# A change to a kernel

A Trainium2 kernel in raw Bass. Each change is traced through the code before it is run; then its result is given, and at the end why.

## The inputs

From the reference program:

~~~python
kernel_name = 'mk_macaron_d1_jaxref_r8_b676f5'
~~~

The reference program's inputs, by name, type and shape:

~~~text
L0_attn_x: float32 [8, 1024, 128]
L0_attn_W_q: float32 [512, 128]
L0_attn_W_k: float32 [512, 128]
L0_attn_W_v: float32 [128, 128]
L0_attn_W_alpha_w: float32 [512, 128]
L0_attn_W_alpha_b: float32 [512]
L0_attn_W_o: float32 [128, 128]
L0_ffn_q_node_w: float32 [15, 128]
L0_ffn_q_node_b: float32 [15]
L0_ffn_q_w1: float32 [16, 128, 64]
L0_ffn_q_b1: float32 [16, 64]
L0_ffn_q_w2: float32 [16, 64, 128]
L0_ffn_q_b2: float32 [16, 128]
L0_ffn_k_node_w: float32 [15, 128]
L0_ffn_k_node_b: float32 [15]
L0_ffn_k_w1: float32 [16, 128, 64]
L0_ffn_k_b1: float32 [16, 64]
L0_ffn_k_w2: float32 [16, 64, 128]
L0_ffn_k_b2: float32 [16, 128]
L0_ffn_v_node_w: float32 [15, 128]
L0_ffn_v_node_b: float32 [15]
L0_ffn_v_w1: float32 [16, 128, 64]
L0_ffn_v_b1: float32 [16, 64]
L0_ffn_v_w2: float32 [16, 64, 128]
L0_ffn_v_b2: float32 [16, 128]
~~~

## The kernel

This version passes the check below. Parts that the changes do not touch are left out, as marked.

~~~python
from contextlib import ExitStack
import concourse.bass as bass
from concourse import mybir
P = 128
D = 128
S = 1024
NB = 8
GB = 4
NG = NB // GB
TB = S // P
NT = GB * TB
NF = 3
NL = 16
FL = NF * NL
HID = 64
NN = NL - 1
SLOTS = -(-(NT + NL - 1) // 4) * 4
QUADS = SLOTS // 4
WCOL = 196
H = 8
DH = 64
HD = H * DH
GH = GB * H
LN_EPS = 1e-5
EPS = 1e-8
ATT_SCALE = 1.0 / float(D) ** 0.5
MIX_SCALE = 1.0 / float(DH) ** 0.5
# ... lines 28 to 34 left out
AX_X = mybir.AxisListType.X
C_ID = 0
C_NEGL = C_ID + P
C_RST = C_NEGL + P
C_THR = C_RST + FL * NT
# ... lines 40 to 42 left out
C_SEL = C_F16 + NF
C_END = C_SEL + GH
class Queue:
    def __init__(self, name, sem):
        self.name, self.sem, self.count, self.items, self.seen = name, sem, 0, [], {}
    def wait(self, *tokens):
        for t in tokens:
            if t is None:
                continue
            if isinstance(t, list):
                self.wait(*t)
                continue
            sem, value = t
            if self.seen.get(sem.name, 0) < value:
                self.seen[sem.name] = value
                self.items.append(lambda e, s=sem, v=value: e.wait_ge(s, v))
    def do(self, fn, *waits):
        self.wait(*waits)
        self.count += 1
        self.items.append(lambda e, f=fn, s=self.sem: f(e).then_inc(s, 1))
        return (self.sem, self.count)
    def quiet(self, fn, *waits):
        self.wait(*waits)
        self.items.append(lambda e, f=fn: f(e))
    def dma(self, fn, flow, *waits):
        self.wait(*waits)
        sem, value = flow.step()
        self.items.append(lambda e, f=fn, s=sem: f(e).then_inc(s, 16))
        return (sem, value)
class Flow:
    def __init__(self, sems):
        self.sems, self.n = sems, 0
    def step(self):
        k = self.n
        self.n += 1
        return self.sems[k % len(self.sems)], 16 * (k // len(self.sems) + 1)
class Slot:
    def __init__(self, ap):
        self.ap, self.free = ap, []
class Ring:
    def __init__(self, slots):
        self.slots, self.n = slots, 0
    def take(self):
        s = self.slots[self.n % len(self.slots)]
        self.n += 1
        return s
def build_kernel(nc, io):
    ctx = ExitStack()
    def sb(name, shape, dt):
        return ctx.enter_context(nc.sbuf_tensor(name, shape, dt))
    def sem(name):
        return ctx.enter_context(nc.semaphore(name))
    def flow(name, n):
        return Flow([sem(f"{name}{i}") for i in range(n)])
    PE = Queue("tensor", sem("s_pe"))
    AC = Queue("scalar", sem("s_act"))
    VE = Queue("vector", sem("s_dve"))
    PO = Queue("gpsimd", sem("s_pool"))
    SP = Queue("sync", sem("s_sp"))
    pairs = [ctx.enter_context(nc.psum_tensor(f"pair{i}", [P, 2, 512], F32)) for i in range(2)]
    singles = [ctx.enter_context(nc.psum_tensor(f"one{i}", [P, 512], F32)) for i in range(4)]
    pair_ring = Ring([Slot(t) for t in pairs])
    bank_ring = Ring([Slot(t) for t in singles])
# ... lines 106 to 112 stand in the diff
    nodew = sb("nodew", [P, NF * NN], F32)
    nodeb = sb("nodeb", [P, NF * NN], F32)
    wq_h = sb("wq_h", [P, 3 * HD], F32R)
    wq_l = sb("wq_l", [P, 3 * HD], F32R)
    wv_h = sb("wv_h", [P, D], F32R)
    wv_l = sb("wv_l", [P, D], F32R)
    wo = sb("wo", [P, D], F32)
    ab_h = sb("ab_h", [1, HD], F32R)
    ab_l = sb("ab_l", [1, HD], F32R)
    one_r = sb("one_r", [1, P], F32R)
    def cc(c, n):
        c = c if c < C_RST else c - FL * NT
        return cst[:, c:c + n]
    ident = cc(C_ID, P)
    X = sb("X", [P, NB * TB, D], F32)
    x_tok = [None] * (NB * TB)
    XH = sb("XH", [P, NT, D], F32)
    xh_free = []
    scr = sb("scr", [P, FL * NT], F32)
    oh = sb("oh", [P, FL * NT], BF16)
    cum = sb("cum", [P, FL * NT], BF16)
    pl = sb("pl", [P, NT * NF, 14], BF16)
# ... lines 135 to 141 stand in the diff
    xq_ring = Ring([Slot(sb(f"xq{i}", [P, 4, D], F32)) for i in range(3)])
    w_ring = Ring([Slot(sb(f"wl{i}", [P, 4, WCOL], F32)) for i in range(3)])
# ... lines 144 to 163 stand in the diff
    wu_free = []
    wu = [sb(f"wu{i}", [2 * GH, S], F32R) for i in range(2)]
    uv_ring = Ring([Slot(sb(f"uv{i}", [P, S], F32)) for i in range(2)])
    yh_ring = Ring([Slot(sb(f"yh{i}", [P, S], F32)) for i in range(1)])
    ysum = Slot(sb("ysum", [P, S], F32))
    seq_slots = [uv_ring.slots[0], uv_ring.slots[1], yh_ring.slots[0], ysum]
# ... lines 170 to 242 stand in the diff
        a = VE.do(lambda e: e.tensor_tensor(w, w, ve, ALU.mult), a)
        a = VE.do(lambda e: e.tensor_scalar(w, w, -0.5, 1.5, ALU.mult, ALU.add), a)
        a = VE.do(lambda e: e.tensor_tensor(r0, r0, w, ALU.mult), a)
        VE.wait(*free)
        for j, i in enumerate(tiles):
            t = VE.do(lambda e, j=j, i=i: e.tensor_scalar(dst[j], X[:, i, :], mv_t[:, j, 0:1], rs_t[:, j:j + 1],
                                                          ALU.subtract, ALU.mult), a)
# ... lines 250 to 277 stand in the diff
            s = VE.do(lambda e, dst=dst, score=score, nbc=nbc: e.tensor_tensor(
                dst, score.ap[:, 0:360].rearrange("p (t n) -> p t n", n=45), nbc, ALU.add), s)
            score.free = [s]
            yield 6.0
        n45 = NT * 45
        a = VE.do(lambda e: e.tensor_scalar(scr[:, 0:n45], scr[:, 0:n45], 0.0, None, ALU.is_ge), s)
        bits = scr[:, 0:n45].rearrange("p (m n) -> p m n", n=NN)
        V = VE.do
        a1 = V(lambda e: e.tensor_copy(pl[:, :, 1], bits[:, :, 0]), a)
# ... lines 287 to 295 left out
            prev = pl[:, :, off:off + 2 * n]
            off += 2 * n
        ohv = oh[:].rearrange("p (f l two i) -> p f l two i", f=NF, two=2, i=NT)
        p4 = prev.rearrange("p (i f) l -> p f l i", f=NF)
        b4 = bits[:, :, 7:15].rearrange("p (i f) l -> p f l i", f=NF)
# ... lines 301 to 310 stand in the diff
        big = scr[:].rearrange("p (c i) -> p c i", i=NT)
        thr = cc(C_THR, NT).unsqueeze(1).to_broadcast([P, FL, NT])
        t = V(lambda e: e.tensor_tensor(big, nn.unsqueeze(2).to_broadcast([P, FL, NT]), thr, ALU.is_gt), t, a)
        t = V(lambda e: e.reduce_sum(m, big, AX_X), t)
        t = V(lambda e: e.tensor_tensor_scan(ci, cc(C_RST16, FL), m, 0.0, ALU.mult, ALU.add), t)
# ... lines 316 to 324 left out
        for f in FORDER:
            bank = bank_ring.take()
            sl_ = slice(f * NL * NT, (f + 1) * NL * NT)
# ... lines 328 to 332 left out
                                                                   ALU.add), r, t)
            bank.free = [r]
            r = V(lambda e, w=w, sl_=sl_: e.tensor_tensor(w, w, oh[:, sl_].rearrange("p (l i) -> p l i", i=NT), ALU.mult), r)
            r = V(lambda e, w=w: e.reduce_sum(posf[:], w.rearrange("p l i -> p i l"), AX_X), r)
            r = V(lambda e, f=f: e.tensor_copy(pos[g][:, f, :], posf[:]), r)
# ... lines 338 to 372 stand in the diff
            x.free = [a]
            xt = xt_ring.take()
            fn = lambda e: e.tensor_copy(xt.ap[:].rearrange("p a b -> p (a b)"), bank.ap[:])
# ... lines 376 to 384 stand in the diff
                                                  start=True, stop=True), tx, tw[j], bank.free)
            xt.free = [a]
            hid = hid_ring.take()
            for j in range(4):
                b1 = w.ap[0:HID, j, HID + D:HID + D + 1]
                if k % 2:
                    b = VE.do(lambda e, j=j, b1=b1: e.tensor_scalar(hid.ap[0:HID, j, :], bank.ap[0:HID, j * P:(j + 1) * P],
                                                                    b1, 0.0, ALU.add, ALU.max), a, hid.free)
                else:
                    b = AC.do(lambda e, j=j, b1=b1: e.activation(hid.ap[0:HID, j, :], bank.ap[0:HID, j * P:(j + 1) * P],
                                                                 ACT.Relu, bias=b1), a, hid.free)
            bank.free = [b]
            st[k] = (hid, b, w, tw)
        def second(k):
            hid, th, w, tw = st.pop(k)
            f, u = todo[k]
            bank = bank_ring.take()
            for j in range(4):
                a = PE.do(lambda e, j=j: e.matmul(bank.ap[:, j * D:(j + 1) * D], hid.ap[:, j, :],
                                                  w.ap[0:HID + 1, j, HID:HID + D], start=True, stop=True), th, bank.free)
            hid.free = [a]
            w.free = [a]
            yo = yo_ring.take()
            fn = lambda e: e.tensor_copy(yo.ap[:].rearrange("p a b -> p (a b)"), bank.ap[:])
            fa = lambda e: e.copy(yo.ap[:].rearrange("p a b -> p (a b)"), bank.ap[:])
            a = AC.do(fa, a, yo.free) if k % 2 else VE.do(fn, a, yo.free)
# ... lines 411 to 553 stand in the diff
                tl = VE.do(lambda e, bank=bank: e.tensor_tensor(mt_l.ap[:], bank.ap[:], mt_h.ap[:].bitcast(F32), ALU.subtract),
# ... lines 555 to 561 stand in the diff
                a = VE.do(lambda e, bank=bank, vd=vd: e.tensor_scalar(vd, bank.ap[:], 0.0, 2.0 * EPS, ALU.is_ge, ALU.mult),
                          a, vt.free)
                a = VE.do(lambda e, bank=bank, vd=vd: e.scalar_tensor_tensor(vd, vd, -EPS, bank.ap[:], ALU.add, ALU.add), a)
                bank.free = [a]
                v_made = a
                yield 4.0
                for j in range(4):
                    r = slice(j * P, (j + 1) * P)
                    i = hb * 4 + j
                    col = slice(b * H, (b + 1) * H)
                    bk = []
                    for n in range(3):
# ... lines 574 to 582 left out
                        if n == 2:
                            PE.do(lambda e, bank=bank: e.matmul(bank.ap[:], one_r[:], ab_h[:], start=False, stop=False))
                            al = PE.do(lambda e, bank=bank: e.matmul(bank.ap[:], one_r[:], ab_l[:], start=False, stop=True))
                        if n == 0:
                            q0 = sp_ring.take()
                            q1 = AC.do(lambda e, bank=bank, q0=q0: e.mul(q0.ap[:], bank.ap[:], MIX_SCALE), a, q0.free)
# ... lines 589 to 600 stand in the diff
                    x = AC.do(lambda e, s=s: e.activation(s.ap[:], s.ap[:], ACT.Ln, bias=1.0), x)
                    x = VE.do(lambda e, s=s, bk=bk: e.scalar_tensor_tensor(s.ap[:], bk[2].ap[:], 0.0, s.ap[:], ALU.max, ALU.add),
                              x)
                    bk[2].free = [x]
# ... lines 605 to 610 left out
        for src, dst, sc in ((tok_a, sa, -1.0), (tok_b, sbb, 1.0)):
# ... lines 612 to 621 left out
        V = VE.do
# ... lines 623 to 636 left out
        VE.wait(*wu_free)
        for w, src in ((wu[0], sa), (wu[1], sbb)):
            h_ = V(lambda e, w=w, src=src: e.tensor_copy(w[0:GH, :], src[:]), a, b_)
            l_ = V(lambda e, w=w, src=src: e.tensor_tensor(w[GH:2 * GH, :], src[:], w[0:GH, :].bitcast(F32), ALU.subtract), h_)
        for s_ in seq_slots:
            s_.free = [l_]
        yield 9.0
        for b in range(GB):
            for h in range(H):
                c = sel[:, b * H + h:b * H + h + 1].to_broadcast([2 * GH, P])
                pu = pair_ring.take()
                pw = pair_ring.take()
                for pp, w in ((pu, wu[1]), (pw, wu[0])):
                    for q in range(2):
                        a = PE.do(lambda e, pp=pp, q=q, c=c, w=w: e.matmul(pp.ap[:, q, :], c, w[:, q * 512:(q + 1) * 512],
                                                                           start=True, stop=True), l_, pp.free)
                    if pp is pu:
                        au = a
                uv = uv_ring.take()
                m = V(lambda e, uv=uv, pu=pu, b=b: e.tensor_tensor(uv.ap[:], pu.ap[:].rearrange("p a b -> p (a b)"),
                                                                  vt.ap[:, b, :], ALU.mult), au, v_made, uv.free)
                pu.free = [m]
                yh = ysum if h == 0 else yh_ring.take()
                n_ = V(lambda e, uv=uv, yh=yh, pw=pw: e.tensor_tensor_scan(
                    yh.ap[:], pw.ap[:].rearrange("p a b -> p (a b)"), uv.ap[:], 0.0, ALU.mult, ALU.add), a, m, yh.free)
                pw.free = [n_]
                uv.free = [n_]
                if h:
                    n_ = V(lambda e, yh=yh: e.tensor_tensor(ysum.ap[:], ysum.ap[:], yh.ap[:], ALU.add), n_)
                    yh.free = [n_]
                yield 3.3
            for q in range(2):
                bank = bank_ring.take()
# ... lines 670 to 673 left out
                t0 = g * NT + b * TB + q * 4
                xv = X[:, t0:t0 + 4, :].rearrange("p a b -> p (a b)")
                t = V(lambda e, xv=xv, bank=bank: e.tensor_tensor(xv, xv, bank.ap[:], ALU.add), a)
                bank.free = [t]
                for j in range(4):
                    x_tok[t0 + j] = [t]
            ysum.free = [a]
        vt.free = [n_]
        wu_free[:] = [a]
    def stream(g):
        for layer in range(2):
            for name, part in (("route", route(g)), ("leaves", leaves(g)), ("attention", attention(g, layer == 1)),
                               ("mixer", mixer(g) if layer == 0 else ())):
                while name in held:
                    yield None
# ... lines 689 to 695 stand in the diff
        r = run[0]
        try:
            cost = next(r[1])
            r[0] = r[0] + cost if cost is not None else run[1][0] + 0.01
        except StopIteration:
            run.remove(r)
    SP.wait(done[-1])
# ... lines 703 to 713 left out
def constants():
# ... lines 715 to 718 left out
    rst = np.ones((FL, NT))
# ... lines 720 to 730 left out
def kernel(**inputs):
# ... lines 732 to 755 left out
    io = {}
    for k, v in arrays.items():
        io[k] = nc.dram_tensor(f"in_{k}", v.shape, mybir.dt.from_np(v.dtype), kind="ExternalInput").ap()
    io["out"] = nc.dram_tensor("out_x", (NB, S, D), F32, kind="ExternalOutput").ap()
# ... lines 760 to 762 left out
~~~

## The check

Each version is built for the chip and then run in the instruction-level simulator with its race detector on. The run must end, and the outputs must be finite and agree with the reference within bounds. A version can fail by a data race, a semaphore race, a deadlock, NaN or inf, wrong values, a read of memory that it has not written, or a refusal by the build. The simulator fills memory that was never written with NaN and refuses most reads of bytes that still belong to an earlier tile.

## Change 1, to the kernel above

~~~diff
--- before.py
+++ after.py
@@ -106,7 +106,6 @@
     xs = {(g, f): nc.dram_tensor(f"xs{g}{f}", [SLOTS * P, D], F32, kind="Internal").ap() for g in range(NG) for f in range(NF)}
     ys = {(g, f): nc.dram_tensor(f"ys{g}{f}", [SLOTS * P, D], F32, kind="Internal").ap() for g in range(NG) for f in range(NF)}
     cst = sb("cst", [P, C_END - FL * NT], F32)
-    rst = sb("rst", [P, FL * NT], BF16)
     negl = sb("negl", [P, P], BF16)
     ones = sb("ones", [P, P], BF16)
     sel = sb("sel", [2 * GH, GH], F32R)
@@ -135,7 +134,7 @@
     stats = sb("stats", [P, TB, 6], F32)
     mv = sb("mv", [P, TB, 2], F32)
     rstd = sb("rstd", [P, 3 * TB], F32)
-    sm = sb("sm", [P, 8, FL], F32)
+    sm = sb("sm", [P, 6, FL], F32)
     posf = sb("posf", [P, NT], F32)
     pos = [sb(f"pos{g}", [P, NF, NT], I32) for g in range(NG)]
     leaf = [sb(f"leaf{g}", [SLOTS, NF], I32) for g in range(NG)]
@@ -144,20 +143,19 @@
     xt_ring = Ring([Slot(sb(f"xt{i}", [P, 4, P], F32)) for i in range(2)])
     hid_ring = Ring([Slot(sb(f"hid{i}", [HID + 1, 4, P], F32)) for i in range(2)])
     yo_ring = Ring([Slot(sb(f"yo{i}", [P, 4, D], F32)) for i in range(2)])
-    raw_ring = Ring([Slot(sb(f"raw{i}", [P, D], F32)) for i in range(6)])
+    raw_ring = Ring([Slot(sb(f"raw{i}", [P, D], F32)) for i in range(5)])
     v_ring = Ring([Slot(sb(f"v{i}", [P, TB, D], F32)) for i in range(2)])
-    qk = {(n, p): Slot(sb(f"{n}{p}", [P, S], F32R)) for n in "qk" for p in "hl"}
-    pr_ring = Ring([Slot(sb(f"pr{i}", [P, S], F32)) for i in range(1)])
+    k_ring = Ring([Slot((sb(f"kh{i}", [P, S], F32R), sb(f"kl{i}", [P, S], F32R))) for i in range(2)])
+    q_ring = Ring([Slot((sb(f"qh{i}", [P, P], F32R), sb(f"ql{i}", [P, P], F32R))) for i in range(2)])
+    pr_ring = Ring([Slot(sb(f"pr{i}", [P, S], F32)) for i in range(2)])
     pt_ring = Ring([Slot(sb(f"pt{i}", [P, 4, P], F32)) for i in range(3)])
     st_ring = Ring([Slot(sb(f"st{i}", [P, 4], F32)) for i in range(4)])
     mt_h = Slot(sb("mt_h", [P, 512], F32R))
     mt_l = Slot(sb("mt_l", [P, 512], F32R))
-    xm = Slot(sb("xm", [P, 4, D], F32))
     m_st = sb("m_st", [P, 4, 6], F32)
     m_mv = sb("m_mv", [P, 4, 2], F32)
     m_rs = sb("m_rs", [P, 12], F32)
-    pr_b = Slot(sb("pr_b", [P, HD], F32))
-    sp_ring = Ring([Slot(sb(f"sp{i}", [P, HD], F32)) for i in range(2)])
+    sp_ring = Ring([Slot(sb(f"sp{i}", [P, HD], F32)) for i in range(3)])
     tok_a = Slot(sb("tok_a", [P, TB, GH], F32))
     tok_b = Slot(sb("tok_b", [P, TB, GH], F32))
     vt = Slot(sb("vt", [P, GB, S], F32))
@@ -170,73 +168,75 @@
     sa, sbb, smx, sl = (s.ap[0:GH] for s in seq_slots)
     f_in = flow("f_in", 1)
     f_const = flow("f_const", 1)
-    f_zero = flow("f_zero", 1)
     f_out = flow("f_out", 1)
     f_xq = flow("f_xq", 3)
     f_w = [flow(f"f_w{j}_", 3) for j in range(4)]
     f_y = flow("f_y", 2)
     f_sc = {(g, f): flow(f"f_sc{g}{f}", 1) for g in range(NG) for f in range(NF)}
-    f_raw = flow("f_raw", 6)
-    f_v = flow("f_v", 2)
+    f_raw = flow("f_raw", 5)
+    f_v = [flow(f"f_v{i}_", 1) for i in range(2)]
     def setup():
-        xq0 = xq_ring.slots[0].ap
-        v0 = v_ring.slots[0].ap.rearrange("p t d -> p (t d)")
-        v1 = v_ring.slots[1].ap.rearrange("p t d -> p (t d)")
-        for c0, n, dst in ((0, C_RST, 0), (C_THR, C_END - C_THR, C_RST)):
-            c = SP.dma(lambda e, c0=c0, n=n, dst=dst: e.dma_start(cst[:, dst:dst + n], io["cst"][:, c0:c0 + n]), f_const)
-        c = SP.dma(lambda e: e.dma_start(nodew[:], io["nodew"]), f_const)
-        c = SP.dma(lambda e: e.dma_start(nodeb[:], io["nodeb"].partition_broadcast(P)), f_const)
+        c = SP.dma(lambda e: e.dma_start(cst[:, 0:C_RST], io["cst"][:, 0:C_RST]), f_const)
+        c = SP.dma(lambda e: e.dma_start(cst[:, C_RST:C_END - FL * NT], io["cst"][:, C_THR:C_END]), f_const)
         xv = io["x"].rearrange("b (t p) d -> p (b t) d", p=P)
         for b in range(NB):
             t = SP.dma(lambda e, b=b: e.dma_start(X[:, b * TB:(b + 1) * TB, :], xv[:, b * TB:(b + 1) * TB, :]), in_flows[b])
             for i in range(TB):
                 x_tok[b * TB + i] = [t]
             if b == 0:
-                c = SP.dma(lambda e: e.dma_start(scr[:], io["cst"][:, C_RST:C_THR]), f_const)
-                c = SP.dma(lambda e: e.dma_start(wo[:], io["wo"]), f_const)
-                c = SP.dma(lambda e: e.dma_start(xq0[:, 0, :], io["wv"]), f_const)
-                c = SP.dma(lambda e: e.dma_start(xq0[0:1, 1:4, :].rearrange("p a b -> p (a b)")[:, 0:384],
-                                                 io["alpha_b"][:, 0:384]), f_const)
-                c = SP.dma(lambda e: e.dma_start(xq_ring.slots[1].ap[0:1, 0, :], io["alpha_b"][:, 384:512]), f_const)
-                c = SP.dma(lambda e: e.dma_start(v0, io["wqka"][:, 0:1024]), f_const)
-                c = SP.dma(lambda e: e.dma_start(v1[:, 0:512], io["wqka"][:, 1024:1536]), f_const)
-        t0 = VE.do(lambda e: e.memset(uv_ring.slots[0].ap[:], 0.0))
+                c = SP.dma(lambda e: e.dma_start(nodew[:], io["nodew"]), f_const)
+                c = SP.dma(lambda e: e.dma_start(nodeb[:], io["nodeb"].partition_broadcast(P)), f_const)
         for r in hid_ring.slots:
-            r.free = [PO.do(lambda e, r=r: e.memset(r.ap[HID:HID + 1], 1.0))]
+            r.free = [VE.do(lambda e, r=r: e.memset(r.ap[HID:HID + 1], 1.0))]
+        zsrc = uv_ring.slots[0].ap
+        t0 = VE.do(lambda e: e.memset(zsrc[:], 0.0))
         VE.do(lambda e: e.memset(ones[:], 1.0))
-        zsrc = uv_ring.slots[0].ap
-        for gf in xs:
-            zv = xs[gf].rearrange("(n p r) d -> n p (r d)", p=P, r=8)
-            for n in range(SLOTS // 8):
-                z = AC.dma(lambda e, n=n, zv=zv: e.dma_start(zv[n], zsrc[:]), f_zero, t0)
-        uv_ring.slots[0].free = [z]
-        V = VE.do
-        V(lambda e: e.tensor_copy(negl[:], cc(C_NEGL, P)), c)
-        V(lambda e: e.tensor_copy(rst[:], scr[:]))
-        V(lambda e: e.tensor_copy(sel[:], cst[0:2 * GH, C_SEL - FL * NT:C_SEL - FL * NT + GH]))
-        V(lambda e: e.memset(one_r[:].bitcast(F32), 1.0))
-        last = None
-        for hi, lo, src in ((wv_h[:], wv_l[:], xq0[:, 0, :]),
-                            (ab_h[:, 0:384], ab_l[:, 0:384], xq0[0:1, 1:4, :].rearrange("p a b -> p (a b)")),
-                            (ab_h[:, 384:512], ab_l[:, 384:512], xq_ring.slots[1].ap[0:1, 0, :]),
+        ones_ready = VE.do(lambda e: e.memset(one_r[:].bitcast(F32), 1.0))
+        zeroed = {}
+        AC.wait(x_tok[TB][0])
+        for g in range(NG):
+            for f in FORDER:
+                zv = xs[g, f].rearrange("(n p r) d -> n p (r d)", p=P, r=8)
+                for n in range(SLOTS // 8):
+                    zeroed[g, f] = AC.dma(lambda e, n=n, zv=zv: e.dma_start(zv[n], zsrc[:]), f_zero[g, f], t0)
+        uv_ring.slots[0].free = list(zeroed.values())
+        return zeroed, c, ones_ready
+    def mixer_weights():
+        v0 = v_ring.slots[0].ap.rearrange("p t d -> p (t d)")
+        v1 = v_ring.slots[1].ap.rearrange("p t d -> p (t d)")
+        SP.dma(lambda e: e.dma_start(wo[:], io["wo"]), f_mw)
+        SP.dma(lambda e: e.dma_start(v1[:, 512:640], io["wv"]), f_mw)
+        SP.dma(lambda e: e.dma_start(v1[0:1, 640:1024], io["alpha_b"][:, 0:384]), f_mw)
+        SP.dma(lambda e: e.dma_start(ysum.ap[0:1, 0:128], io["alpha_b"][:, 384:512]), f_mw)
+        SP.dma(lambda e: e.dma_start(v0, io["wqka"][:, 0:1024]), f_mw)
+        c = SP.dma(lambda e: e.dma_start(v1[:, 0:512], io["wqka"][:, 1024:1536]), f_mw)
+        VE.wait(c)
+        VE.do(lambda e: e.tensor_copy(sel[:], cst[0:2 * GH, C_SEL - FL * NT:C_SEL - FL * NT + GH]))
+        for hi, lo, src in ((wv_h[:], wv_l[:], v1[:, 512:640]),
+                            (ab_h[:, 0:384], ab_l[:, 0:384], v1[0:1, 640:1024]),
+                            (ab_h[:, 384:512], ab_l[:, 384:512], ysum.ap[0:1, 0:128]),
                             (wq_h[:, 0:1024], wq_l[:, 0:1024], v0),
                             (wq_h[:, 1024:1536], wq_l[:, 1024:1536], v1[:, 0:512])):
-            a = V(lambda e, hi=hi, src=src: e.tensor_copy(hi, src))
-            last = V(lambda e, hi=hi, lo=lo, src=src: e.tensor_tensor(lo, src, hi.bitcast(F32), ALU.subtract), a)
-        for s in xq_ring.slots + v_ring.slots:
+            a = VE.do(lambda e, hi=hi, src=src: e.tensor_copy(hi, src))
+            last = VE.do(lambda e, hi=hi, lo=lo, src=src: e.tensor_tensor(lo, src, hi.bitcast(F32), ALU.subtract), a)
+        for s in v_ring.slots + [ysum]:
             s.free = [last]
-        return z, c, last
+        return last
     in_flows = [flow(f"f_in{b}_", 1) for b in range(NB)]
-    zeroed, _, ready = setup()
+    f_mw = flow("f_mw", 1)
+    FORDER = (1, 0, 2)
+    f_zero = {(g, f): flow(f"f_zero{g}{f}_", 1) for g in range(NG) for f in range(NF)}
+    zeroed, cst_tok, ones_ready = setup()
+    negl_ready = VE.do(lambda e: e.tensor_copy(negl[:], cc(C_NEGL, P)), cst_tok)
     out_dram = io["out"].rearrange("b (t p) d -> p (b t) d", p=P)
     def norm(tiles, dst, st_t, mv_t, rs_t, free, src_tok):
         n = len(tiles)
         for j, i in enumerate(tiles):
             a = VE.do(lambda e, j=j, i=i: e.bn_stats(st_t[:, j, :], X[:, i, :]), *src_tok[i])
         for j in range(n):
-            a = VE.do(lambda e, j=j: e.bn_aggr(mv_t[:, j, :], st_t[:, j, :]), a)
+            c = VE.do(lambda e, j=j: e.bn_aggr(mv_t[:, j, :], st_t[:, j, :]), a)
         r0, ve, w = rs_t[:, 0:n], rs_t[:, n:2 * n], rs_t[:, 2 * n:3 * n]
-        a = VE.do(lambda e: e.tensor_scalar(ve, mv_t[:, 0:n, 1], LN_EPS, None, ALU.add), a)
+        a = VE.do(lambda e: e.tensor_scalar(ve, mv_t[:, 0:n, 1], LN_EPS, None, ALU.add), c)
         a = AC.do(lambda e: e.activation(r0, ve, ACT.Ln), a)
         a = AC.do(lambda e: e.activation(r0, r0, ACT.Exp, scale=-0.5), a)
         a = VE.do(lambda e: e.tensor_tensor(w, r0, r0, ALU.mult), a)
@@ -250,28 +250,31 @@
         return t
     sc_done = {}
     def route(g):
-        for hb in range(GB):
+        def normed(hb):
             tiles = [g * NT + hb * TB + j for j in range(TB)]
             dst = [XH[:, hb * TB + j, :] for j in range(TB)]
-            t = norm(tiles, dst, stats, mv, rstd, xh_free, x_tok)
-            if hb == GB - 1:
+            return norm(tiles, dst, stats, mv, rstd, xh_free, x_tok)
+        nt = normed(0)
+        for hb in range(GB):
+            t = nt
+            if hb + 1 < GB:
+                nt = normed(hb + 1)
+            else:
                 del xh_free[:]
             score = bank_ring.take()
             for q in range(2):
                 bank = bank_ring.take()
-                if bank is score:
-                    raise ValueError("bank in use")
                 for j in range(4):
                     i = hb * TB + q * 4 + j
                     a = PE.do(lambda e, j=j, i=i, bank=bank: e.transpose(bank.ap[:, j * P:(j + 1) * P], XH[:, i, :], ident),
-                              t, bank.free, ready)
+                              t, bank.free, cst_tok)
                 xt = xt_ring.take()
                 a = AC.do(lambda e, xt=xt, bank=bank: e.copy(xt.ap[:].rearrange("p a b -> p (a b)"), bank.ap[:]), a, xt.free)
                 bank.free = [a]
                 for j in range(4):
                     k = q * 4 + j
-                    s = PE.do(lambda e, j=j, k=k, xt=xt, score=score: e.matmul(score.ap[:, k * 45:k * 45 + 45], xt.ap[:, j, :], nodew[:],
-                                                                  start=True, stop=True), a, score.free)
+                    s = PE.do(lambda e, j=j, k=k, xt=xt, score=score: e.matmul(
+                        score.ap[:, k * 45:k * 45 + 45], xt.ap[:, j, :], nodew[:], start=True, stop=True), a, score.free)
                 xt.free = [s]
             nbc = nodeb[:].unsqueeze(1).to_broadcast([P, TB, NF * NN])
             dst = scr[:, hb * TB * 45:(hb + 1) * TB * 45].rearrange("p (t n) -> p t n", n=45)
@@ -301,10 +304,14 @@
         for f in range(NF):
             a1 = V(lambda e, f=f: e.tensor_tensor(ohv[:, f, :, 1, :], p4[:, f], b4[:, f], ALU.mult), a)
             a2 = V(lambda e, f=f: e.tensor_tensor(ohv[:, f, :, 0, :], p4[:, f], ohv[:, f, :, 1, :], ALU.subtract), a1)
-        a = V(lambda e: e.tensor_tensor_scan(cum[:], rst[:], oh[:], 0.0, ALU.mult, ALU.add), a2)
+        rst = scr[:, 0:FL * NT // 2].bitcast(BF16)
+        a = V(lambda e: e.memset(rst, 1.0), a2)
+        a = V(lambda e: e.memset(rst.rearrange("p (c i) -> p c i", i=NT)[:, :, 0:1], 0.0), a)
+        a = V(lambda e: e.tensor_tensor_scan(cum[:], rst, oh[:], 0.0, ALU.mult, ALU.add), a)
         tot = bank_ring.take()
         c3 = cum[:].rearrange("p (c i) -> p c i", i=NT)
-        t = PE.do(lambda e: e.matmul(tot.ap[:, 0:FL], ones[:], c3[:, :, NT - 1], start=True, stop=True), a, tot.free)
+        t = PE.do(lambda e: e.matmul(tot.ap[:, 0:FL], ones[:], c3[:, :, NT - 1], start=True, stop=True), a, tot.free,
+                  negl_ready, ones_ready)
         m, ci, base, nn = sm[:, 0, :], sm[:, 1, :], sm[:, 2, :], sm[:, 3, :]
         t = V(lambda e: e.tensor_copy(nn, tot.ap[:, 0:FL]), t)
         tot.free = [t]
@@ -338,35 +345,38 @@
             for i in range(NT):
                 tk = PO.dma(lambda e, f=f, i=i: e.indirect_dma_start(
                     xs[g, f], bass.IndirectOffsetOnAxis(ap=pos[g][:, f, i:i + 1], axis=0), XH[:, i, :], None),
-                    f_sc[g, f], r, zeroed)
+                    f_sc[g, f], r, zeroed[g, f])
             sc_done[g, f] = tk
             xh_free.append(tk)
             yield 3.0
         leaf_tok[g] = u
     leaf_tok = {}
-    FORDER = (1, 0, 2)
     y_done = {}
     y_last = [None]
     def leaves(g):
         todo = [(f, u) for f in FORDER for u in range(QUADS)]
         n = len(todo)
         st = {}
-        def load(k):
+        def load_x(k):
             f, u = todo[k]
             c0 = u * 4 * P
             x = xq_ring.take()
+            tx = SP.dma(lambda e: e.dma_start(x.ap[:], xs[g, f][c0:c0 + 4 * P].rearrange("(t p) d -> p t d", p=P)),
+                        f_xq, x.free, sc_done[g, f])
+            xin[k] = (x, tx)
+        def load_w(k):
+            f, u = todo[k]
             w = w_ring.take()
-            tx = SP.dma(lambda e, x=x: e.dma_start(x.ap[:], xs[g, f][c0:c0 + 4 * P].rearrange("(t p) d -> p t d", p=P)),
-                        f_xq, x.free, sc_done[g, f])
             tw = []
             for j in range(4):
-                def go(e, j=j, w=w):
+                def go(e, j=j):
                     r = e.value_load(leaf[g][u * 4 + j:u * 4 + j + 1, f:f + 1], min_val=0, max_val=FL - 1)
                     return e.dma_start(w.ap[:, j, :], io["wp"][bass.ds(r, 1)].rearrange("o p c -> p (o c)"))
                 tw.append(SP.dma(go, f_w[j], w.free, leaf_tok[g]))
-            st[k] = (x, tx, w, tw)
+            win[k] = (w, tw)
+        xin, win = {}, {}
         def turn(k):
-            x, tx, w, tw = st[k]
+            x, tx = xin.pop(k)
             bank = bank_ring.take()
             for j in range(4):
                 a = PE.do(lambda e, j=j: e.transpose(bank.ap[:, j * P:(j + 1) * P], x.ap[:, j, :], ident), tx, bank.free)
@@ -376,9 +386,10 @@
             fa = lambda e: e.copy(xt.ap[:].rearrange("p a b -> p (a b)"), bank.ap[:])
             a = AC.do(fa, a, xt.free) if k % 2 else VE.do(fn, a, xt.free)
             bank.free = [a]
-            st[k] = (xt, a, w, tw)
+            st[k] = (xt, a)
         def first(k):
-            xt, tx, w, tw = st[k]
+            xt, tx = st[k]
+            w, tw = win.pop(k)
             bank = bank_ring.take()
             for j in range(4):
                 a = PE.do(lambda e, j=j: e.matmul(bank.ap[0:HID, j * P:(j + 1) * P], w.ap[:, j, 0:HID], xt.ap[:, j, :],
@@ -411,143 +422,181 @@
             bank.free = [a]
             c0 = u * 4 * P
             t = SP.dma(lambda e: e.dma_start(ys[g, f][c0:c0 + 4 * P].rearrange("(t p) d -> p t d", p=P), yo.ap[:]),
-                       f_y, a, y_read.get((g, f)))
+                       f_y, a)
             yo.free = [t]
             y_done[g, f] = [y_last[0], t]
             y_last[0] = t
-        load(0)
-        for k in range(n + 2):
-            if 0 <= k - 2:
-                second(k - 2)
-            if k + 1 < n and k + 1 >= 1:
-                load(k + 1)
-            if 0 <= k - 1 < n:
-                first(k - 1)
+        for k in range(3):
+            load_x(k)
+        for k in range(3):
+            load_w(k)
+        turn(0)
+        for k in range(n + 1):
             if k < n:
-                turn(k)
+                first(k)
+            if k + 1 < n:
+                turn(k + 1)
+            if k:
+                second(k - 1)
+                if k + 2 < n:
+                    load_w(k + 2)
+            if k + 3 < n:
+                load_x(k + 3)
             yield 2.3
-    y_read = {}
     def attention(g, last_layer):
-        for b in range(GB):
-            gathered = {}
-            for name, f in (("k", 1), ("q", 0)):
-                hi, lo = qk[name, "h"], qk[name, "l"]
-                for q in range(2):
-                    bank = bank_ring.take()
-                    for j in range(4):
-                        raw = raw_ring.take()
-                        i = b * TB + q * 4 + j
-                        t = PO.dma(lambda e, raw=raw, i=i, f=f: e.indirect_dma_start(
-                            raw.ap[:], None, ys[g, f], bass.IndirectOffsetOnAxis(ap=pos[g][:, f, i:i + 1], axis=0)),
-                            f_raw, raw.free, y_done[g, f])
-                        a = PE.do(lambda e, raw=raw, j=j, bank=bank: e.transpose(bank.ap[:, j * P:(j + 1) * P], raw.ap[:], ident),
-                                  t, bank.free)
-                        raw.free = [a]
-                    y_read[g, f] = t
-                    c = slice(q * 512, (q + 1) * 512)
-                    a = AC.do(lambda e, bank=bank, c=c, hi=hi: e.copy(hi.ap[:, c], bank.ap[:]), a, hi.free)
-                    a2 = VE.do(lambda e, bank=bank, c=c, hi=hi, lo=lo: e.tensor_tensor(
-                        lo.ap[:, c], bank.ap[:], hi.ap[:, c].bitcast(F32), ALU.subtract), a, lo.free)
-                    bank.free = [a2]
-                    gathered[name] = a2
-                    if q == 0 and b < 0:
-                        yield 1.0
-            v = v_ring.take()
-            for i in range(TB):
-                tv = PO.dma(lambda e, v=v, i=i, b=b: e.indirect_dma_start(
+        kk, vv, qq, state = {}, {}, {}, {}
+        n_q = GB * TB
+        def fetch(f, i):
+            raw = raw_ring.take()
+            t = PO.dma(lambda e: e.indirect_dma_start(
+                raw.ap[:], None, ys[g, f], bass.IndirectOffsetOnAxis(ap=pos[g][:, f, i:i + 1], axis=0)),
+                f_raw, raw.free, y_done[g, f])
+            return raw, t
+        def split(hi, lo, bank, cols, a, free):
+            a = AC.do(lambda e: e.copy(hi, bank.ap[:, 0:cols]), a, free)
+            a = VE.do(lambda e: e.tensor_tensor(lo, bank.ap[:, 0:cols], hi.bitcast(F32), ALU.subtract), a)
+            bank.free = [a]
+            return a
+        def keys(b, half, raws):
+            if half == 0:
+                kk[b] = [k_ring.take(), []]
+            slot = kk[b][0]
+            bank = bank_ring.take()
+            for j, (raw, t) in enumerate(raws):
+                a = PE.do(lambda e, j=j, raw=raw: e.transpose(bank.ap[:, j * P:(j + 1) * P], raw.ap[:], ident), t, bank.free)
+                raw.free = [a]
+            c = slice(half * 512, (half + 1) * 512)
+            kk[b][1].append(split(slot.ap[0][:, c], slot.ap[1][:, c], bank, 512, a, slot.free))
+        def query(n, raw, t):
+            slot = q_ring.take()
+            bank = bank_ring.take()
+            a = PE.do(lambda e: e.transpose(bank.ap[:, 0:P], raw.ap[:], ident), t, bank.free)
+            raw.free = [a]
+            qq[n] = (slot, split(slot.ap[0][:], slot.ap[1][:], bank, P, a, slot.free))
+        def fetch_v(b, i0, i1):
+            if i0 == 0:
+                vv[b] = [v_ring.take(), []]
+            v = vv[b][0]
+            for i in range(i0, i1):
+                t = PO.dma(lambda e, i=i: e.indirect_dma_start(
                     v.ap[:, i, :], None, ys[g, 2], bass.IndirectOffsetOnAxis(ap=pos[g][:, 2, b * TB + i:b * TB + i + 1], axis=0)),
-                    f_v, v.free, y_done[g, 2])
-            y_read[g, 2] = tv
-            ready_qk = [gathered["k"], gathered["q"]]
-            state = {}
-            def scores(i, half):
-                if half == 0:
-                    state[i] = pair_ring.take()
-                s = state[i]
-                r = slice(i * P, (i + 1) * P)
-                c = slice(half * 512, (half + 1) * 512)
-                PE.do(lambda e: e.matmul(s.ap[:, half, :], qk["q", "h"].ap[:, r], qk["k", "h"].ap[:, c], start=True, stop=False),
-                      *ready_qk, s.free)
-                PE.do(lambda e: e.matmul(s.ap[:, half, :], qk["q", "h"].ap[:, r], qk["k", "l"].ap[:, c], start=False, stop=False))
-                a = PE.do(lambda e: e.matmul(s.ap[:, half, :], qk["q", "l"].ap[:, r], qk["k", "h"].ap[:, c], start=False,
-                                             stop=True))
-                for sl_ in qk.values():
-                    sl_.free = [a]
-                if half == 1:
-                    st = st_ring.take()
-                    m = VE.do(lambda e: e.reduce_max(st.ap[:, 0:1], s.ap[:].rearrange("p a b -> p (a b)"), AX_X), a, st.free)
-                    m = VE.do(lambda e: e.tensor_scalar(st.ap[:, 1:2], st.ap[:, 0:1], -ATT_SCALE, None, ALU.mult), m)
-                    state[i] = (s, st, m)
-            def expo(i):
-                s, st, m = state[i]
-                pr = pr_ring.take()
-                x = AC.do(lambda e: e.activation(pr.ap[:], s.ap[:].rearrange("p a b -> p (a b)"), ACT.Exp, bias=st.ap[:, 1:2],
-                                                 scale=ATT_SCALE, accum_out=st.ap[:, 2:3]), m, pr.free)
-                s.free = [x]
-                state[i] = (pr, st, x)
-            def turn(i, half):
-                pr, st, x = state[i]
-                bank = bank_ring.take()
-                for j in range(4):
-                    c = half * 4 + j
-                    a = PE.do(lambda e, j=j, c=c: e.transpose(bank.ap[:, j * P:(j + 1) * P], pr.ap[:, c * P:(c + 1) * P], ident),
-                              x, bank.free)
-                pr.free = [a]
-                pt = pt_ring.take()
-                a = VE.do(lambda e: e.tensor_copy(pt.ap[:].rearrange("p a b -> p (a b)"), bank.ap[:]), a, pt.free) if half else \
-                    AC.do(lambda e: e.copy(pt.ap[:].rearrange("p a b -> p (a b)"), bank.ap[:]), a, pt.free)
-                bank.free = [a]
-                return pt, a
-            def values(i, half, pt, a, o):
-                for j in range(4):
-                    c = half * 4 + j
-                    r = PE.do(lambda e, j=j, c=c, v=v: e.matmul(o.ap[:, 0:D], pt.ap[:, j, :], v.ap[:, c, :], start=(c == 0),
-                                                           stop=(c == TB - 1)), a, o.free, v_tok)
-                pt.free = [r]
-                return r
-            def close(i, o, r):
-                pr, st, x = state.pop(i)
-                t = VE.do(lambda e: e.tensor_scalar(st.ap[:, 3:4], st.ap[:, 2:3], 2.0, None, ALU.mult), x)
-                t = VE.do(lambda e: e.reciprocal(st.ap[:, 3:4], st.ap[:, 3:4]), t)
-                xi = g * NT + b * TB + i
-                t = VE.do(lambda e: e.scalar_tensor_tensor(X[:, xi, :], o.ap[:, 0:D], st.ap[:, 3:4], X[:, xi, :],
-                                                           ALU.mult, ALU.add), t, r)
-                o.free = [t]
-                st.free = [t]
-                x_tok[xi] = [t]
-                return t
-            v_tok = [tv, (f_v.sems[(f_v.n - 2) % 2], 16 * ((f_v.n - 2) // 2 + 1))]
-            yield 4.0
-            scores(0, 0)
-            scores(0, 1)
-            expo(0)
-            yield 1.5
-            for i in range(TB):
-                pt0, a0 = turn(i, 0)
-                if i + 1 < TB:
-                    scores(i + 1, 0)
-                pt1, a1 = turn(i, 1)
-                o = bank_ring.take()
-                r = values(i, 0, pt0, a0, o)
-                if i + 1 < TB:
-                    scores(i + 1, 1)
-                    expo(i + 1)
-                r = values(i, 1, pt1, a1, o)
-                t = close(i, o, r)
-                v.free = [r]
-                yield 4.0
-            if last_layer:
+                    f_v[b % 2], v.free, y_done[g, 2])
+            vv[b][1] = [t]
+        def scores(n, half):
+            slot, tq = qq[n]
+            ks, tk = kk[n // TB]
+            if half == 0:
+                state[n] = pair_ring.take()
+            s = state[n]
+            c = slice(half * 512, (half + 1) * 512)
+            (qh, ql), (kh, kl) = slot.ap, ks.ap
+            PE.do(lambda e: e.matmul(s.ap[:, half, :], qh[:], kh[:, c], start=True, stop=False), tq, tk, s.free)
+            PE.do(lambda e: e.matmul(s.ap[:, half, :], qh[:], kl[:, c], start=False, stop=False))
+            a = PE.do(lambda e: e.matmul(s.ap[:, half, :], ql[:], kh[:, c], start=False, stop=True))
+            slot.free = [a]
+            ks.free = [a]
+            if half == 1:
+                st = st_ring.take()
+                m = VE.do(lambda e: e.reduce_max(st.ap[:, 0:1], s.ap[:].rearrange("p a b -> p (a b)"), AX_X), a, st.free)
+                m = VE.do(lambda e: e.tensor_scalar(st.ap[:, 1:2], st.ap[:, 0:1], -ATT_SCALE, None, ALU.mult), m)
+                state[n] = (s, st, m)
+        def expo(n):
+            s, st, m = state[n]
+            pr = pr_ring.take()
+            x = AC.do(lambda e: e.activation(pr.ap[:], s.ap[:].rearrange("p a b -> p (a b)"), ACT.Exp, bias=st.ap[:, 1:2],
+                                             scale=ATT_SCALE, accum_out=st.ap[:, 2:3]), m, pr.free)
+            s.free = [x]
+            state[n] = (pr, st, x)
+        def turn(n, half):
+            pr, st, x = state[n]
+            bank = bank_ring.take()
+            for j in range(4):
+                c = half * 4 + j
+                a = PE.do(lambda e, j=j, c=c: e.transpose(bank.ap[:, j * P:(j + 1) * P], pr.ap[:, c * P:(c + 1) * P], ident),
+                          x, bank.free)
+            pr.free = [a]
+            pt = pt_ring.take()
+            if half:
+                a = VE.do(lambda e: e.tensor_copy(pt.ap[:].rearrange("p a b -> p (a b)"), bank.ap[:]), a, pt.free)
+            else:
+                a = AC.do(lambda e: e.copy(pt.ap[:].rearrange("p a b -> p (a b)"), bank.ap[:]), a, pt.free)
+            bank.free = [a]
+            return pt, a
+        def values(n, half, pt, a, o):
+            v, tv = vv[n // TB]
+            for j in range(4):
+                c = half * 4 + j
+                r = PE.do(lambda e, j=j, c=c: e.matmul(o.ap[:, 0:D], pt.ap[:, j, :], v.ap[:, c, :], start=(c == 0),
+                                                       stop=(c == TB - 1)), a, o.free, tv)
+            pt.free = [r]
+            v.free = [r]
+            return r
+        def close(n, o, r):
+            pr, st, x = state.pop(n)
+            t = VE.do(lambda e: e.tensor_scalar(st.ap[:, 3:4], st.ap[:, 2:3], 2.0, None, ALU.mult), x)
+            t = VE.do(lambda e: e.reciprocal(st.ap[:, 3:4], st.ap[:, 3:4]), t)
+            xi = g * NT + n
+            t = VE.do(lambda e: e.scalar_tensor_tensor(X[:, xi, :], o.ap[:, 0:D], st.ap[:, 3:4], X[:, xi, :],
+                                                       ALU.mult, ALU.add), t, r)
+            o.free = [t]
+            st.free = [t]
+            x_tok[xi] = [t]
+            return t
+        keys(0, 0, [fetch(1, i) for i in range(4)])
+        first_q = [fetch(0, i) for i in range(2)]
+        keys(0, 1, [fetch(1, 4 + i) for i in range(4)])
+        yield 2.0
+        for n in range(2):
+            query(n, *first_q[n])
+            scores(n, 0)
+            scores(n, 1)
+            if n == 0:
+                fetch_v(0, 0, TB)
+                nq = fetch(0, 2)
+        query(2, *nq)
+        expo(0)
+        yield 4.0
+        for n in range(n_q):
+            b, i = divmod(n, TB)
+            more = b + 1 < GB
+            if i in (2, 4) and more:
+                raws = [fetch(1, (b + 1) * TB + (i - 2) * 2 + j) for j in range(4)]
+            if n + 3 < n_q:
+                nq = fetch(0, n + 3)
+            if i in (5, 6) and more:
+                fetch_v(b + 1, (i - 5) * 4, (i - 4) * 4)
+            pt0, a0 = turn(n, 0)
+            if n + 1 < n_q:
+                expo(n + 1)
+            if n + 2 < n_q:
+                scores(n + 2, 0)
+            pt1, a1 = turn(n, 1)
+            o = bank_ring.take()
+            r = values(n, 0, pt0, a0, o)
+            if n + 2 < n_q:
+                scores(n + 2, 1)
+            r = values(n, 1, pt1, a1, o)
+            t = close(n, o, r)
+            yield 4.1
+            if n + 3 < n_q:
+                query(n + 3, *nq)
+            if i in (2, 4) and more:
+                keys(b + 1, (i - 2) // 2, raws)
+                yield 0.5
+            if last_layer and i == TB - 1:
                 c = slice((g * GB + b) * TB, (g * GB + b + 1) * TB)
                 done.append(SP.dma(lambda e, c=c: e.dma_start(out_dram[:, c, :], X[:, c, :]), f_out, t))
     done = []
     def mixer(g):
+        ready = mixer_ready[0]
         for b in range(GB):
             for hb in range(2):
                 t0 = g * NT + b * TB + hb * 4
-                t = norm([t0 + j for j in range(4)], [xm.ap[:, j, :] for j in range(4)], m_st, m_mv, m_rs, xm.free, x_tok)
+                xm = sp_ring.take()
+                t = norm([t0 + j for j in range(4)], [xm.ap[:, j * D:(j + 1) * D] for j in range(4)], m_st, m_mv, m_rs, xm.free, x_tok)
                 bank = bank_ring.take()
                 for j in range(4):
-                    a = PE.do(lambda e, j=j, bank=bank: e.transpose(bank.ap[:, j * P:(j + 1) * P], xm.ap[:, j, :], ident),
+                    a = PE.do(lambda e, j=j, bank=bank, xm=xm: e.transpose(bank.ap[:, j * P:(j + 1) * P], xm.ap[:, j * D:(j + 1) * D], ident),
                               t, bank.free)
                 xm.free = [a]
                 a = AC.do(lambda e, bank=bank: e.copy(mt_h.ap[:], bank.ap[:]), a, mt_h.free)
@@ -555,7 +604,7 @@
                            a, mt_l.free)
                 bank.free = [tl]
                 bank = bank_ring.take()
-                PE.do(lambda e, bank=bank: e.matmul(bank.ap[:], wv_h[:], mt_h.ap[:], start=True, stop=False), tl, bank.free)
+                PE.do(lambda e, bank=bank: e.matmul(bank.ap[:], wv_h[:], mt_h.ap[:], start=True, stop=False), tl, bank.free, ready)
                 PE.do(lambda e, bank=bank: e.matmul(bank.ap[:], wv_h[:], mt_l.ap[:], start=False, stop=False))
                 a = PE.do(lambda e, bank=bank: e.matmul(bank.ap[:], wv_l[:], mt_h.ap[:], start=False, stop=True))
                 vd = vt.ap[:, b, hb * 512:(hb + 1) * 512]
@@ -589,12 +638,11 @@
                             bank.free = [q1]
                         if n == 1:
                             p = VE.do(lambda e, bk=bk, q0=q0: e.tensor_tensor(
-                                pr_b.ap[:], q0.ap[:], bk[1].ap[:], ALU.mult), a, q1, pr_b.free)
+                                q0.ap[:], q0.ap[:], bk[1].ap[:], ALU.mult), a, q1)
                             bk[1].free = [p]
+                            p = VE.do(lambda e, i=i, col=col, q0=q0: e.reduce_sum(
+                                tok_b.ap[:, i, col], q0.ap[:].rearrange("p (h d) -> p h d", h=H), AX_X), p, tok_b.free)
                             q0.free = [p]
-                            p = VE.do(lambda e, i=i, col=col: e.reduce_sum(
-                                tok_b.ap[:, i, col], pr_b.ap[:].rearrange("p (h d) -> p h d", h=H), AX_X), p, tok_b.free)
-                            pr_b.free = [p]
                     s = sp_ring.take()
                     x = AC.do(lambda e, s=s, bk=bk: e.activation(s.ap[:], bk[2].ap[:], ACT.Abs), al, s.free)
                     x = AC.do(lambda e, s=s: e.activation(s.ap[:], s.ap[:], ACT.Exp, scale=-1.0), x)
@@ -689,7 +737,10 @@
                 held.add(name)
                 yield from part
                 held.discard(name)
+                if name == "route" and g == 0 and layer == 0:
+                    mixer_ready.append(mixer_weights())
     held = set()
+    mixer_ready = []
     run = [[0.0, stream(0)], [OFFSET, stream(1)]]
     while run:
         run.sort(key=lambda r: r[0])
~~~

### Trace

1. Diff in order.
- SBUF: `rst` buffer dropped, `sm` 8→6 rows, `raw_ring` 6→5 slots, `qk` replaced by `k_ring` (2) and `q_ring` (2), `pr_ring` 1→2, `xm` and `pr_b` dropped, `sp_ring` 2→3.
- Semaphores: `f_zero` per (g,f), `f_raw` 6→5, `f_v` one per slot, `f_mw` new.
- `setup` is split: the mixer weights move to `mixer_weights`, staged in the `v_ring` slots and `ysum`. The `hid` memset moves from PO to VE.
- `norm`: `bn_aggr` waits are flattened. `route`: the next norm is emitted one block early, the bank check is removed, and `rst` becomes a bitcast of `scr`. Scatters wait `zeroed[g, f]`.
- `leaves`: loads split into `load_x` and `load_w`, a new order of stages, and the `y_read` wait removed.
- `attention`: rewritten as a pipeline over 32 query tiles with `fetch`, `keys`, `query`, `fetch_v`.
- `mixer`: `xm` comes from `sp_ring`, the product goes in place into `q0`, and there is a `ready` wait.

2. Constants. `f_const` now carries four DMAs (two `cst`, `nodew`, `nodeb`), so `cst_tok` is value 64, the full sum. VE waits on it at `negl_ready` before it reads `nodeb`; PE waits on it at the first transpose, ahead of `ident` and `nodew`. `ones` is memset before `ones_ready` on VE's counter, and the `tot` matmul waits `negl_ready, ones_ready`. Later uses on PE stand behind that wait.

3. Zero fill. SLOTS = 48, so `zv` has 6 blocks of 128 x 1024, and each (g,f) semaphore ends at 96. The scatter waits exactly 96 for its own tensor. `uv_ring.slots[0].free` lists all six tokens, so the source is protected.

4. `mixer_weights`. It runs in the same generator step that ends route(0), before any `fetch_v`. The six `f_mw` DMAs give 96, and `VE.wait(c)` takes the sum. `v1` is used as 0:512, 512:640 and 640:1024, disjoint ranges. `v_ring` and `ysum` get `free = [last]`, which the gathers wait on through `v.free`. The mixer's first matmul waits `ready`. That move is ordered.

5. `rst` inside `scr`: `scr[:, 0:768].bitcast(BF16)` is 1536 bf16, the shape of `oh`. Do live `bits` still lie there? Their last reader shown is the `ohv` loop. The memset waits `a2`, the last op of that loop on VE's counter, and the scan waits both memsets. `big` is written only behind the `tot` matmul, which waits the scan. Closed.

6. `norm` one block ahead. It shares `stats`, `mv` and `rstd`. The second block's ACT write of `r0` waits the VE op on `ve`, whose count is above the first block's final `tensor_scalar`, so the earlier reads are over. All four norms are emitted before `del xh_free[:]` at hb = 3. `score` plus two banks makes three of four slots, with no yield between, so the removed check never fires.

7. `leaves`, n = 36. Before the loop: x 0,1,2 and w 0,1,2. At k=1, `second(0)` frees w slot 0 and then `load_w(3)` takes it. At k=0, `load_x(3)` takes x slot 0, already freed by `turn(0)`. Middle k=20: `load_w(22)` takes slot 1, freed by `second(19)`; `load_x(23)` takes slot 2, freed by `turn(20)` at k=19. Last k=36: only `second(35)`. The `f_w` and `f_xq` semaphores stay aligned with slots.

8. `y_read` removed. Can a layer 1 store overtake a layer 0 gather of `ys`? The gather is waited by PE (`t` in `keys` and `query`, `tv` in `values`). The result reaches X in `close`, then `x_tok`, norm, scatter, `load_x`, and finally the store. That chain orders them, given each gather is waited.

9. `raw_ring` with 5 slots at the start of `attention`. The takes run:
- `keys(0, 0, [fetch(1, i) for i in range(4)])`: takes 0,1,2,3, slots 0-3. `keys` then sets their `free`.
- `first_q = [fetch(0, i) for i in range(2)]`: takes 4 and 5, slots 4 and 0. No transpose is emitted yet, so the slots' `free` is not updated.
- `keys(0, 1, [fetch(1, 4 + i) for i in range(4)])`: takes 6,7,8,9, slots 1,2,3,4.
Take 9 is slot 4, still held by `first_q[0]`. Does `raw.free` stop it? `raw.free = [a]` for that fetch is set only in `query(0, *first_q[0])`, which comes after. In the first attention slot 4's `free` is `[]`, and `y_done[g, f]` concerns only DRAM `ys`.

10. Consequence. Two indirect gathers from the gpsimd queue write raw slot 4: query tile 0 (`f_raw` semaphore 4 to 16) and key tile 7 (to 32). PO waits nothing between them. The Trainium skill's DMA page says that two DMAs on one queue are not ordered in their writes without a wait on the first one's completion. So there is a write-write race. PE waits 32 for the key transpose, and `query(0)` then asks for 16, already seen, and reads whatever landed, most likely the key tile. The ring is used only in attention and the two takes are always 5 apart, so no starting position avoids it.

11. The loop's use of the ring: at i=2, 4 `raws` and one `nq` are held, five slots, with the earlier `nq` already consumed by `query`. That fits, so only the prologue overflows.

12. `q_ring`: `query(n+3)` reuses the slot of n+1, freed by `scores(n+1)`. `k_ring` alternates per b, and `keys(b+1)` waits the scores of b-1. `fetch_v` uses `f_v[b % 2]`, with the final value being the sum of 8 gathers per block. Those hold.

13. `pair_ring` across yields: `scores(n+2)` is emitted before `yield 4.1`, but `expo(n+2)` only after it, so one pair stays held with an old `free`. A mixer step of the other stream takes `pu` and `pw`, both slots, and could write the held one. Whether the streams overlap there depends on `OFFSET` and on mixer yields that are left out, so this is a possible second race.

14. `mixer` in place: `q0` as output and input has equal elementwise addresses; `reduce_sum` waits `p`, then `q0.free = [p]`. `xm` from `sp_ring` is [P, 512], freed by the transpose. Both hold.

15. Weighing. The certain fault is the reuse of raw slot 4 in the prologue of the first attention, two unordered gathers into the same SBUF bytes, met on every schedule. The pair hazard is conditional and of the same class. Wrong values would follow from either, but the race detector should report the overlapping writes first. Forecast: a data race.

Verdict before the run: it fails with a data race (chance of passing: 4 in 100).

### Result

The version failed with a data race.

~~~text
RaceCondition: Single-core race (core 0)
WRITE(raw4) without proper synchronization with prior op WRITE(raw4) that updates f_raw4 to 16, but this WRITE only waited on f_raw4 >= 0. Both are SDMA packets (numbered per (queue, engine) ring, over the whole run, in the order their producers registered them): prior is packets on SWDGE queue 0 (qPoolDynamic) engines 0,1,2,3,4,5,6,7,8,9,10,11,12,13,14,15 (#100 on engine 0); current is packets on SWDGE queue 0 (qPoolDynamic) engines 0,1,2,3,4,5,6,7,8,9,10,11,12,13,14,15 (#105 on engine 0): same ring (engine 0), but no packet from #100 up to (not including) #105 carries DMB or WB, and a bit on [cut]
Prior Instruction I-16571 :  PL DMACopy out=[dt.float32@raw4_set:[[128, 128], [1, 128]]] in=[dt.float32@ys00_set:[[128, 6144], [1, 128]], dt.int32@pos0_set:[[96, 128], [1, 1]], R[Pool_last_index_16569]] queue=qPoolDynamic mode=Copy oob_is_err=True cce_op=AluOpType.bypass single_packet=False ant_dge_precooked=False  update:S[f_raw4]+=16
Current Instruction I-16590 :  PL DMACopy out=[dt.float32@raw4_set:[[128, 128], [1, 128]]] in=[dt.float32@ys01_set:[[128, 6144], [1, 128]], dt.int32@pos0_set+39:[[96, 128], [1, 1]], R[Pool_last_index_16588]] queue=qPoolDynamic mode=Copy oob_is_err=True cce_op=AluOpType.bypass single_packet=False ant_dge_precooked=False  update:S[f_raw4]+=16
~~~

## Trying a fix

Steps 9 and 10 found it: I-16571, query tile 0 from ys00, and I-16590, key tile 7 from ys01, share raw4 before its release is recorded. Step 13 names the same slip: a pair held across a yield. Both need each release recorded before the next take.

~~~diff
--- before.py
+++ after.py
@@ -544,6 +544,6 @@
             return t
         keys(0, 0, [fetch(1, i) for i in range(4)])
+        keys(0, 1, [fetch(1, 4 + i) for i in range(4)])
         first_q = [fetch(0, i) for i in range(2)]
-        keys(0, 1, [fetch(1, 4 + i) for i in range(4)])
         yield 2.0
         for n in range(2):
@@ -556,4 +556,5 @@
         query(2, *nq)
         expo(0)
+        expo(1)
         yield 4.0
         for n in range(n_q):
@@ -567,6 +568,4 @@
                 fetch_v(b + 1, (i - 5) * 4, (i - 4) * 4)
             pt0, a0 = turn(n, 0)
-            if n + 1 < n_q:
-                expo(n + 1)
             if n + 2 < n_q:
                 scores(n + 2, 0)
@@ -576,4 +575,5 @@
             if n + 2 < n_q:
                 scores(n + 2, 1)
+                expo(n + 2)
             r = values(n, 1, pt1, a1, o)
             t = close(n, o, r)
~~~

Eight key fetches now use raw slots 0 to 4 and 0 to 2, and the `first_q` fetches use 3 and 4, all with recorded releases. No pair stays held at a yield. Two `pr` slots suffice, because `turn(n, 1)` frees one before `expo(n + 2)`; three of four `st` slots are held. No buffer grows. Left-out lines and a fault behind the first one remain the risk. Chance of passing: 79 in 100.

The patched version passed the check.

The run confirms that the patched version passes the check, not which hunk was needed; it was not run on a chip. The swap cures the prologue race and gives up fetching queries before the second key group. The `expo` hunks were not tested alone and give up the deferred `expo`. The slots in the forecast hold for the first attention. In `leaves`, `turn(k + 1)` holds an `xt` slot over the yield; `route` takes from that ring too, so it needs the same look.

## Why change 1 failed

The deciding rule comes from the code: a token guards only what was recorded before the take. Before the change, each gather's transpose was emitted, and `raw.free` set, before the next `take`; `expo(i + 1)` likewise stood before the yield.

A chip would be harmed by the prologue: a later write is not ordered after an earlier one even within one ring. Were the writes ordered, query tile 0 would likely still hold key data (not run).

The trace in hindsight. The forecast of a data race was right; step 9 decided it by counting the takes. It stopped one short: `nq = fetch(0, 2)` is take 10, on slot 0, emitted before `query(1, ...)` sets the token for take 5, so the prologue holds a second race of the same kind, which the same swap removes. Step 10 has one false clause, "PO waits nothing between them": take 5 reuses slot 0 and waits for its PE transpose, and takes 6 to 8 add waits on the transposes of slots 1 to 3. None concerns `f_raw4`, so the finding stands.

The first result settles that prologue race and no other doubt. Step 13's held pair rested on the left-out `OFFSET`, and the message does not test it. The patched version no longer has it, since `expo(n + 2)` now stands before the yield. Whether it would have struck is not run.

To carry over. When a change prefetches into a ring whose `free` token is set only by the later consumer, count the takes between each take and its consumer's emission, the prologue and, where another stream shares the ring, the yields included, against the number of slots.
